# A change to a kernel

A Trainium2 kernel in raw Bass. Each change is traced through the code before it is run; then its result is given, and at the end why.

## The inputs

From the reference program:

~~~python
kernel_name = 'mk_prb_d1_jaxref_r8_8f213f'
~~~

The reference program's inputs, by name, type and shape:

~~~text
L0_attn_x: float32 [4, 1024, 128]
L0_attn_W_attn: float32 [384, 128]
L0_attn_W_proj: float32 [128, 128]
L0_attn_lora_attn_A: float32 [128, 64]
L0_attn_lora_attn_B: float32 [64, 384]
L0_attn_lora_proj_A: float32 [128, 64]
L0_attn_lora_proj_B: float32 [64, 128]
L0_attn_bn_gamma: float32 [384]
L0_attn_bn_beta: float32 [384]
L0_ffn_W_fc: float32 [512, 128]
L0_ffn_ln_w: float32 [512]
L0_ffn_ln_b: float32 [512]
L0_ffn_W_proj: float32 [128, 512]
~~~

## The kernel

This version passes the check below. Parts that the changes do not touch are left out, as marked.

~~~python
from contextlib import ExitStack
import concourse.bass as bass
from concourse import mybir
F32, F16, BF16 = mybir.dt.float32, mybir.dt.float16, mybir.dt.bfloat16
ALU = mybir.AluOpType
ACT = mybir.ActivationFunctionType
AXX = mybir.AxisListType.X
REDUCE_ABSMAX = bass.bass_isa.ReduceOp.absmax
P = 128
BATCH, T, C, R, H = 4, 1024, 128, 64, 512
TOKENS = BATCH * T
NT = TOKENS // P
GT = 4
NG = NT // GT
QT = T // P
HC = H // P
LN_EPS, BN_EPS, Q_EPS = 1e-5, 1e-5, 1e-6
XS = 16.0
# ... lines 19 to 21 left out
SLOTS = 2
MASKED = -float(2 ** 36)
ORDER = [0, 2, 4, 6, 7, 5, 3, 1]
# ... lines 25 to 30 stand in the diff
def block_kernel(nc, x_d, w_d, lora_d, out_d):
    x_v = x_d.rearrange("b (n p) c -> p (b n) c", p=P)
    out_v = out_d.rearrange("b (n p) c -> p (b n) c", p=P)
    with ExitStack() as ctx:
        def sb(name, shape, dt=F32):
            return ctx.enter_context(nc.sbuf_tensor(name, shape, dt))
        def sem(name):
            return ctx.enter_context(nc.semaphore(name))
        x_sb = sb("x_sb", [P, NT, C])
        w_sb = sb("w_sb", [P, W_COLS + N_COLS])
        lora_sb = sb("lora_sb", [R, L_END])
        ident = sb("ident", [P, P])
        ident_bf = sb("ident_bf", [P, P], BF16)
        mask_bf = sb("mask_bf", [P, P], BF16)
# ... lines 45 to 51 stand in the diff
        ln_tmp = sb("ln_tmp", [P, 3, NT])
        ln_nmean = sb("ln_nmean", [P, NT])
# ... lines 54 to 59 stand in the diff
        below = sb("below", [P, H], F16)
        wq_fc = sb("wq_fc", [P, H], F16)
        wq_pf = sb("wq_pf", [P, HC, C], F16)
        wq_pf32 = sb("wq_pf32", [P, HC, C])
        lnb_bc = sb("lnb_bc", [P, HC, P])
        lnw_abs = sb("lnw_abs", [P, 2])
        lnw_s = sb("lnw_s", [P, HC])
        ffn_scale = sb("ffn_scale", [P, 2])
        wm = sb("wm", [P, 3, C])
        wmT = sb("wmT", [P, 3 * C])
        woT = sb("woT", [P, C])
        two_proj = sb("two_proj", [P, C])
        gram = sb("gram", [P, C + 1])
# ... lines 73 to 77 left out
        amax = sb("amax", [P, 10])
        m_f = sb("m_f", [P, C + 1])
        u_f = sb("u_f", [P, C])
# ... lines 81 to 84 left out
        bias4 = sb("bias4", [P, GT, C])
        g_ring = sb("g_ring", [P, 2, GT, H])
# ... lines 87 to 91 left out
        z_hi = sb("z_hi", [P, 2, HC, GT * P], F16)
        z_lo = sb("z_lo", [P, 2, HC, GT * P], F16)
# ... lines 94 to 103 left out
        rowsum_s = sb("rowsum_s", [P, 4])
        rinv = sb("rinv", [P, 4])
        banks = ctx.enter_context(nc.psum_tensor("banks", [P, 8, 512], F32))
# ... lines 107 to 118 stand in the diff
        xn_act, xn_pool, xT_done, xhi_done, xlo_done, gram_done = (
# ... lines 120 to 125 stand in the diff
        zT_done, zhi_done, zlo_done, f_done, fout_done, fadd_done = (
            sem("zT_done"), sem("zhi_done"), sem("zlo_done"), sem("f_done"), sem("fout_done"), sem("fadd_done"))
        gram_cp, bn_z, bn_arg, bn_pow, bn_w, m_mm = (
            sem("gram_cp"), sem("bn_z"), sem("bn_arg"), sem("bn_pow"), sem("bn_w"), sem("m_mm"))
        m_abs, m_all, m_split, bias_done = sem("m_abs"), sem("m_all"), sem("m_split"), sem("bias_done")
        q_mm, qhi_done, qlo_done = sem("q_mm"), sem("qhi_done"), sem("qlo_done")
        u_mm, uhi_done, ulo_done, badd_done = sem("u_mm"), sem("uhi_done"), sem("ulo_done"), sem("badd_done")
# ... lines 133 to 138 left out
        def wait(eng, semaphore, value):
            if not isinstance(value, int) or value > 0:
                eng.wait_ge(semaphore, value)
        class Sequence:
            def __init__(self, eng, semaphore):
                self.eng, self.semaphore, self.count = eng, semaphore, 0
# ... lines 145 to 152 stand in the diff
        def tokens(n, k=1):
# ... lines 154 to 163 stand in the diff
                    sp.wait_ge(fin_done, QT * b + k + 1 + SLOTS)
                    sp.dma_start(out_v[:, row, :], x_sb[:, row, :]).then_inc(out_done, 16)
            sp.wait_ge(out_done, 16 * NT)
# ... lines 167 to 210 stand in the diff
                    pool.wait_ge(farg_done, 2 * g + half + 1)
                    seq.link(nc.gpsimd.tensor_tensor(f_r[:, u, 0, two], f_arg[:, u, 0, two], neg_half[:, 0:2], ALU.pow))
                    nc.gpsimd.tensor_tensor(f_r[:, u, 1, two], f_r[:, u, 0, two], f_arg[:, u, 1, two],
                                            ALU.mult).then_inc(fr_done, 1)
                    pool.wait_ge(fr_done, 2 * g + half + 1)
                    for t in range(2 * half, 2 if half == 0 else 3):
                        nc.gpsimd.tensor_scalar(g_ring[:, u, t, :], g_ring[:, u, t, :], f_r[:, u, 0, t:t + 1],
                                                f_r[:, u, 1, t:t + 1], ALU.mult, ALU.add).then_inc(z_pool, 1)
            def f_add(g):
                pool.wait_ge(fout_done, g + 1)
                rows = x_sb[:, GT * g:GT * (g + 1), :].rearrange("p t c -> p (t c)")
                nc.gpsimd.tensor_tensor(rows, rows, f_out[:, g % 2, :], ALU.add).then_inc(fadd_done, 1)
# ... lines 223 to 239 stand in the diff
            def exp_bias(b, k):
                n, par = QT * b + k, k % 2
                pool.wait_ge(max_done, n + 1)
                nc.gpsimd.tensor_tensor(nbias[:, par:par + 1], nmax[:, par:par + 1], amax[:, 8:9],
                                        ALU.mult).then_inc(nb_done, 1)
            def scale_sum(b, k):
                n, slot = QT * b + k, k % 4
# ... lines 247 to 258 left out
            with pool.Fori(0, BATCH - 1) as b:
                attend(b, False)
            attend(BATCH - 1, True)
# ... lines 262 to 311 stand in the diff
                nc.scalar.activation(g_ring[:, u, 3, :], g_ring[:, u, 3, :], ACT.Identity, bias=f_r[:, u, 1, 3:4],
# ... lines 313 to 342 stand in the diff
            with act.Fori(0, NG // 2) as p:
                for u in range(2):
                    g = 2 * p + u
                    act.wait_ge(q_mm, g + 1)
                    nc.scalar.activation(qT_hi[:, tokens(GT * g, GT)], banks[:, 5 + 2 * u, :], ACT.Identity,
                                         bias=amax[:, 9:10]).then_inc(qhi_done, 1)
                    act.wait_ge(u_mm, g + 1)
                    nc.scalar.activation(u_hi[:, bass.ds(GT * g, GT), :], banks[:, 6 - 6 * u, :], ACT.Copy).then_inc(uhi_done, 1)
            def exps(b, k):
                n, par, slot, width = QT * b + k, k % 2, k % 4, P * (ORDER[k] + 1)
# ... lines 353 to 384 left out
        def _(dve):
            seq = Sequence(dve, dve_seq)
            dve.sem_inc(qlo_done, SLOTS)
# ... lines 388 to 460 stand in the diff
            def f_stats(g, u):
                def stats(t):
                    dve.wait_ge(gelu_done, GT * g + t + 1)
                    seq.mark(nc.vector.bn_stats(fst[:, u, t, :], g_ring[:, u, t, :]))
                def aggregate(half):
                    for t in (2 * half, 2 * half + 1):
                        seq.mark(nc.vector.bn_aggr(f_mv[:, u, t, :], fst[:, u, t, :]))
                def arguments(half):
                    two = slice(2 * half, 2 * half + 2)
                    nc.vector.tensor_scalar(f_arg[:, u, 1, two], f_mv[:, u, two, 0], -1.0, None, ALU.mult)\
                        .then_inc(fneg_done, 1)
                    nc.vector.tensor_scalar(f_arg[:, u, 0, two], f_mv[:, u, two, 1], LN_EPS, None, ALU.add)\
                        .then_inc(farg_done, 1)
# ... lines 474 to 480 stand in the diff
                arguments(0)
                aggregate(1)
                seq.settle()
                arguments(1)
            F_STATS = 2 * GT
            def z_low(g, u):
# ... lines 487 to 497 stand in the diff
            seq.link(nc.vector.tensor_scalar(bn[:, 1, :], zb[:, :, C], 1.0 / (XS * TOKENS), None, ALU.mult))
            seq.link(nc.vector.tensor_tensor(bn[:, 2, :], bn[:, 1, :], bn[:, 1, :], ALU.mult))
            seq.link(nc.vector.scalar_tensor_tensor(bn[:, 3, :], bn[:, 0, :], 1.0 / (XS * XS * TOKENS), bn[:, 2, :],
# ... lines 501 to 506 stand in the diff
            seq.link(nc.vector.tensor_tensor(bn[:, 8, :], beta_c, bn[:, 7, :], ALU.subtract))
            seq.mark(nc.vector.tensor_tensor(bn[:, 9, 0:1], bn[:, 6, 0:1], bn[:, 6, 1:2], ALU.mult))
            nc.vector.tensor_tensor(bn[:, 10, 0:1], bn[:, 8, 0:1], bn[:, 6, 1:2], ALU.mult).then_inc(bn_w, 1)
            nc.vector.tensor_scalar(wv_scaled[:], wm[:, 2, :], bn[:, 6, 2:3], None, ALU.mult).then_inc(bn_w, 1)
# ... lines 511 to 527 stand in the diff
            seq.settle()
            seq.mark(nc.vector.reciprocal(amax[:, 6:8], amax[:, 4:6]))
            seq.mark(nc.vector.tensor_scalar(amax[:, 8:9], amax[:, 4:5], float(C) ** -0.5 / (XS * XS), None, ALU.mult))
# ... lines 531 to 535 left out
            seq.mark(nc.vector.tensor_copy(u_hi_w[:], u_f[:]))
            seq.mark(nc.vector.tensor_scalar(amax[:, 9:10], m_f[:, C:C + 1], XS, None, ALU.mult))
            seq.settle()
# ... lines 539 to 554 stand in the diff
                    g = 2 * p + u
                    dve.wait_ge(qhi_done, g + 1)
                    nc.vector.scalar_tensor_tensor(qT_lo[:, tokens(GT * g, GT)], banks[:, 5 + 2 * u, :], amax[:, 9:10],
                                                   qT_hi[:, tokens(GT * g, GT)], ALU.add, ALU.subtract).then_inc(qlo_done, 1)
# ... lines 559 to 562 left out
            def row_max(b, k):
                n, par = QT * b + k, k % 2
                dve.wait_ge(s_done, n + 1)
                nc.vector.tensor_reduce(
                    nmax[:, par:par + 1],
                    banks[:, 2 * par:2 * par + 2, :].rearrange("p a n -> p (a n)")[:, 0:P * (ORDER[k] + 1)],
                    axis=AXX, op=ALU.max, negate=True).then_inc(max_done, 1)
            def e_low(b, k):
                n, par = QT * b + k, k % 2
                dve.wait_ge(pv_done, n - 1 + SLOTS)
                for c in range(CHUNKS[k]):
                    j0, j1 = GT * c, min(GT * (c + 1), ORDER[k] + 1)
                    dve.wait_ge(ehi_done, BATCH_CHUNKS * b + CHUNK0[k] + c + 1)
                    nc.vector.scalar_tensor_tensor(eT_lo[:, par, j0:j1, :].rearrange("p j t -> p (j t)"),
                                                   banks[:, 5 + (CHUNK0[k] + c) % 2, 0:P * (j1 - j0)], ES,
                                                   eT_hi[:, par, j0:j1, :].rearrange("p j t -> p (j t)"),
                                                   ALU.mult, ALU.subtract).then_inc(elo_done, 1)
            def row_inverse(b, k):
                n, slot = QT * b + k, k % 4
                dve.wait_ge(sum_done, n + 1)
                seq.mark(nc.vector.reciprocal(rinv[:, slot:slot + 1], rowsum_s[:, slot:slot + 1]))
            def finish(b, k):
# ... lines 585 to 591 stand in the diff
            row_max(0, 0)
            row_max(0, 1)
            e_low(0, 0)
# ... lines 595 to 611 left out
            attend(BATCH - 1, True)
        @block.tensor
        def _(pe):
# ... lines 615 to 702 stand in the diff
            mm(banks[:, 7, 257:257 + C], bv_bc[:], two_proj[:], start=True, stop=False)
# ... lines 704 to 718 stand in the diff
                for u in range(2):
                    g = 2 * p + u
                    xs = tokens(GT * g, GT)
                    q_bank = banks[:, 5 + 2 * u, :]
                    pe.wait_ge(qlo_done, g - 1 + SLOTS)
                    pe.wait_ge(ulo_done, g - 1 + SLOTS)
# ... lines 725 to 727 left out
                    for t in range(GT):
                        n, to = GT * g + t, banks[:, 6 - 6 * u, tokens(t)]
                        mm(to, xT_hi[:, tokens(n)], u_hi_w[:], start=True, stop=False)
                        mm(to, xT_hi[:, tokens(n)], u_lo_w[:], start=False, stop=False)
                        last = mm(to, xT_lo[:, tokens(n)], u_hi_w[:], start=False, stop=True)
# ... lines 733 to 749 left out
            def transpose_probs(b, k):
                n, par = QT * b + k, k % 2
                pe.wait_ge(exp_done, n + 1 + SLOTS)
                for c in range(CHUNKS[k]):
                    chunk = CHUNK0[k] + c
                    pe.wait_ge(elo_done, BATCH_CHUNKS * b + chunk - 1 + SLOTS)
                    for j in range(GT * c, min(GT * (c + 1), ORDER[k] + 1)):
                        last = nc.tensor.transpose(banks[:, 5 + chunk % 2, tokens(j - GT * c)], e_ring[:, par, tokens(j)],
                                                   ident[:])
                    last.then_inc(eT_done, 1)
            def attend_values(b, k):
                n, par, blocks = QT * b + k, k % 2, ORDER[k] + 1
                pe.wait_ge(elo_done, BATCH_CHUNKS * b + CHUNK0[k] + CHUNKS[k] + SLOTS)
                pe.wait_ge(fin_done, n - 1 + SLOTS)
                to = banks[:, 4 + 3 * par, 0:C]
                for j in range(blocks):
                    vh = u_hi[:, bass.ds(QT * b + j, 1), :].rearrange("p o c -> p (o c)")
                    vl = u_lo[:, bass.ds(QT * b + j, 1), :].rearrange("p o c -> p (o c)")
                    mm(to, eT_hi[:, par, j, :], vh, start=(j == 0), stop=False)
# ... lines 769 to 774 stand in the diff
            def attend(b, last):
                for k in range(QT):
# ... lines 777 to 811 left out
~~~

## The check

Each version is built for the chip and then run in the instruction-level simulator with its race detector on. The run must end, and the outputs must be finite and agree with the reference within bounds. A version can fail by a data race, a semaphore race, a deadlock, NaN or inf, wrong values, a read of memory that it has not written, or a refusal by the build. The simulator fills memory that was never written with NaN and refuses most reads of bytes that still belong to an earlier tile.

## Change 1, to the kernel above

~~~diff
--- before.py
+++ after.py
@@ -25,6 +25,11 @@
 CHUNKS = [1 if i < GT else 2 for i in ORDER]
 CHUNK0 = [sum(CHUNKS[:k]) for k in range(QT)]
 BATCH_CHUNKS = sum(CHUNKS)
+LN_BLOCKS = [(0, 4), (4, 8), (8, 16), (16, 24), (24, 32)]
+LN_BLOCK_OF = [next(i for i, (a, b) in enumerate(LN_BLOCKS) if a <= GT * g < b) for g in range(NG)]
+XN_SLOTS = 4
+XT_BANKS = [5, 6]
+ZT_BANKS = [2, 3, 5, 6]
 W_FC, W_PF, W_QKV, W_QKVT, W_O, W_OT, W_COLS = 0, 512, 1024, 1408, 1792, 1920, 2048
 N_COLS = 2 * HC + 6
 L_AT, L_B, L_PAT, L_PB, L_END = 0, 128, 512, 640, 768
@@ -45,7 +50,7 @@
         ones = sb("ones", [P, P])
         az = sb("az", [R, 3, 3 * C])
         neg_half = sb("neg_half", [P, 2 * GT])
-        xn_ring = sb("xn_ring", [P, 2, GT, C + 1])
+        xn_ring = sb("xn_ring", [P, XN_SLOTS, GT, C + 1])
         xT_hi = sb("xT_hi", [P, TOKENS], F16)
         xT_lo = sb("xT_lo", [P, TOKENS], F16)
         ln_st = sb("ln_st", [P, NT, 6])
@@ -54,6 +59,8 @@
         ln_arg = sb("ln_arg", [P, NT])
         ln_r = sb("ln_r", [P, NT])
         ln_nb = sb("ln_nb", [P, NT])
+        table_in = sb("table_in", [P, 1])
+        table_out = sb("table_out", [P, 2])
         wabs = sb("wabs", [P, 2])
         thr = sb("thr", [P, 4])
         abs_junk = sb("abs_junk", [P, H])
@@ -107,12 +114,12 @@
         cols = w_sb[:, W_COLS:W_COLS + N_COLS]
         lnw_c, lnb_c = cols[:, 0:HC], cols[:, HC:2 * HC]
         gamma_c, beta_c = cols[:, 2 * HC:2 * HC + 3], cols[:, 2 * HC + 3:2 * HC + 6]
-        x_in = [sem(f"x_in{k}") for k in range(4)]
+        x_in = [sem(f"x_in{k}") for k in range(len(LN_BLOCKS))]
         wfc_in, w_in, lora_in = sem("wfc_in"), sem("w_in"), sem("lora_in")
         consts = sem("consts")
         dve_seq = sem("dve_seq")
         pool_seq = sem("pool_seq")
-        wabs_done, thr_sum = sem("wabs_done"), sem("thr_sum")
+        wabs_done, thr_sum, table_ready = sem("wabs_done"), sem("thr_sum"), sem("table_ready")
         wq_fc_done, wq_pf_done = sem("wq_fc_done"), sem("wq_pf_done")
         ln_stats_done, ln_nmean_done, fneg_done = sem("ln_stats_done"), sem("ln_nmean_done"), sem("fneg_done")
         ln_arg_done, ln_nb_done = sem("ln_arg_done"), sem("ln_nb_done")
@@ -120,6 +127,7 @@
             sem("xn_act"), sem("xn_pool"), sem("xT_done"), sem("xhi_done"), sem("xlo_done"), sem("gram_done"))
         prep_mm, prep_wm, woT_done, two_mm, two_done = (
             sem("prep_mm"), sem("prep_wm"), sem("woT_done"), sem("two_mm"), sem("two_done"))
+        pf32_done, lnb_done = sem("pf32_done"), sem("lnb_done")
         lnw_red, lnw_all, lnw_done = sem("lnw_red"), sem("lnw_all"), sem("lnw_done")
         h_done, gelu_done, farg_done = sem("h_done"), sem("gelu_done"), sem("farg_done")
         fr_done, z_pool, z_act = sem("fr_done"), sem("z_pool"), sem("z_act")
@@ -145,8 +153,8 @@
             def mark(self, instruction):
                 instruction.then_inc(self.semaphore, 1)
                 self.count = self.count + 1
-            def settle(self):
-                self.eng.wait_ge(self.semaphore, self.count)
+            def settle(self, running=0):
+                self.eng.wait_ge(self.semaphore, self.count - running)
             def link(self, instruction):
                 self.mark(instruction)
                 self.settle()
@@ -154,10 +162,11 @@
             return bass.ds(n * P, k * P)
         @block.sync
         def _(sp):
-            for k in range(4):
-                if k == 1:
+            for k, (first, end) in enumerate(LN_BLOCKS):
+                if k == 3:
                     sp.dma_start(w_sb[:, W_FC:W_PF], w_d[:, W_FC:W_PF]).then_inc(wfc_in, 16)
-                sp.dma_start(x_sb[:, 8 * k:8 * k + 8, :], x_v[:, 8 * k:8 * k + 8, :]).then_inc(x_in[k], 16)
+                sp.dma_start(x_sb[:, first:end, :], x_v[:, first:end, :]).then_inc(x_in[k], 16)
+            sp.dma_start(w_sb[:, W_PF:], w_d[:, W_PF:]).then_inc(w_in, 16)
             with sp.Fori(0, BATCH) as b:
                 for k in range(QT):
                     row = bass.ds(QT * b + ORDER[k], 1)
@@ -167,44 +176,49 @@
         @block.gpsimd
         def _(pool):
             seq = Sequence(pool, pool_seq)
-            nc.gpsimd.memset(ones[:], 1.0).then_inc(consts, 1)
+            pool.sem_inc(fadd_done, SLOTS)
+            nc.gpsimd.memset(table_in[:], 0.0).then_inc(table_ready, 1)
             seq.mark(nc.gpsimd.memset(neg_half[:], -0.5))
             seq.mark(nc.gpsimd.memset(ident[:], 0.0))
-            seq.mark(nc.gpsimd.memset(ident_bf[:], 0.0))
-            seq.mark(nc.gpsimd.memset(mask_bf[:], 0.0))
-            seq.mark(nc.gpsimd.memset(az[:], 0.0))
             seq.settle()
             nc.gpsimd.affine_select(out=ident[:], in_=ident[:], compare_op=ALU.not_equal, fill=1.0,
                                     base=0, pattern=[[-1, P]], channel_multiplier=1).then_inc(consts, 1)
             nc.gpsimd.memset(xn_ring[:, :, :, C:C + 1], 1.0).then_inc(consts, 1)
+            nc.gpsimd.memset(ones[:], 1.0).then_inc(consts, 1)
+            seq.mark(nc.gpsimd.memset(ident_bf[:], 0.0))
+            seq.mark(nc.gpsimd.memset(mask_bf[:], 0.0))
+            def ln_norm(k):
+                first, end = LN_BLOCKS[k]
+                block_tiles = slice(first, end)
+                pool.wait_ge(ln_arg_done, k + 1)
+                seq.link(nc.gpsimd.tensor_tensor(ln_r[:, block_tiles], ln_arg[:, block_tiles], neg_half[:, 0:end - first], ALU.pow))
+                nc.gpsimd.tensor_tensor(ln_nb[:, block_tiles], ln_nmean[:, block_tiles], ln_r[:, block_tiles],
+                                        ALU.mult).then_inc(ln_nb_done, 1)
+                pool.wait_ge(ln_nb_done, k + 1)
+                for g in range(first // GT, end // GT):
+                    wait(pool, gram_done, g + 1 - XN_SLOTS)
+                    n = GT * g + GT - 1
+                    nc.gpsimd.tensor_scalar(xn_ring[:, g % XN_SLOTS, GT - 1, 0:C], x_sb[:, n, :], ln_r[:, n:n + 1],
+                                            ln_nb[:, n:n + 1], ALU.mult, ALU.add).then_inc(xn_pool, 1)
+            ln_norm(0)
+            ln_norm(1)
+            seq.mark(nc.gpsimd.memset(az[:], 0.0))
+            ln_norm(2)
+            seq.settle()
+            pool.wait_ge(lora_in, 16)
+            for m in range(3):
+                spread = az[:, m, :].rearrange("r (i three) -> r i three", three=3)[:, :, m]
+                nc.gpsimd.tensor_copy(spread, lora_sb[:, L_AT:L_AT + C]).then_inc(consts, 1)
+            ln_norm(3)
+            pool.wait_ge(lnw_red, 1)
+            nc.gpsimd.partition_all_reduce(lnw_abs[:, 1:2], lnw_abs[:, 0:1], P, REDUCE_ABSMAX).then_inc(lnw_all, 1)
+            ln_norm(4)
             nc.gpsimd.affine_select(out=ident_bf[:], in_=ident_bf[:], compare_op=ALU.not_equal, fill=1.0,
                                     base=0, pattern=[[-1, P]], channel_multiplier=1).then_inc(consts, 1)
             nc.gpsimd.affine_select(out=mask_bf[:], in_=mask_bf[:], compare_op=ALU.is_ge, fill=MASKED,
                                     base=0, pattern=[[-1, P]], channel_multiplier=1).then_inc(consts, 1)
-            pool.wait_ge(lora_in, 16)
-            for m in range(3):
-                spread = az[:, m, :].rearrange("r (i three) -> r i three", three=3)[:, :, m]
-                nc.gpsimd.tensor_copy(spread, lora_sb[:, L_AT:L_AT + C]).then_inc(consts, 1)
-            def ln_norm(p):
-                eight = slice(8 * p, 8 * p + 8)
-                pool.wait_ge(ln_arg_done, p + 1)
-                seq.link(nc.gpsimd.tensor_tensor(ln_r[:, eight], ln_arg[:, eight], neg_half[:], ALU.pow))
-                nc.gpsimd.tensor_tensor(ln_nb[:, eight], ln_nmean[:, eight], ln_r[:, eight],
-                                        ALU.mult).then_inc(ln_nb_done, 1)
-                pool.wait_ge(ln_nb_done, p + 1)
-                for u in range(2):
-                    g = 2 * p + u
-                    wait(pool, gram_done, g - 1)
-                    for t in range(2, GT):
-                        n = GT * g + t
-                        nc.gpsimd.tensor_scalar(xn_ring[:, u, t, 0:C], x_sb[:, n, :], ln_r[:, n:n + 1],
-                                                ln_nb[:, n:n + 1], ALU.mult, ALU.add).then_inc(xn_pool, 1)
-            ln_norm(0)
-            ln_norm(1)
-            ln_norm(2)
-            pool.wait_ge(lnw_red, 1)
-            nc.gpsimd.partition_all_reduce(lnw_abs[:, 1:2], lnw_abs[:, 0:1], P, REDUCE_ABSMAX).then_inc(lnw_all, 1)
-            ln_norm(3)
+            pool.wait_ge(w_in, 16)
+            nc.gpsimd.tensor_copy(lnb_bc[:], lnb_c.unsqueeze(2).broadcast_to([P, HC, P])).then_inc(lnb_done, 1)
             def normalise(g, u):
                 for half in range(2):
                     two = slice(2 * half, 2 * half + 2)
@@ -223,17 +237,19 @@
             for g in range(NG):
                 normalise(g, g % 2)
                 if g == 0:
+                    pool.wait_ge(wq_pf_done, 1)
+                    nc.gpsimd.tensor_copy(wq_pf32[:], wq_pf[:]).then_inc(pf32_done, 1)
                     pool.wait_ge(bn_arg, 1)
                     nc.gpsimd.tensor_tensor(bn[:, 5, :], bn[:, 4, :], neg_half[:, 0:3], ALU.pow).then_inc(bn_pow, 1)
-                if g == 2:
-                    pool.wait_ge(m_abs, 1)
+                if g == 3:
+                    pool.wait_ge(m_abs, 2)
                     nc.gpsimd.partition_all_reduce(amax[:, 2:4], amax[:, 0:2], P, REDUCE_ABSMAX).then_inc(m_all, 1)
-                if g >= 2:
-                    f_add(g - 2)
-            f_add(NG - 2)
-            f_add(NG - 1)
+                if g >= 3:
+                    f_add(g - 3)
+            for g in range(NG - 3, NG):
+                f_add(g)
             with pool.Fori(0, NG) as g:
-                pool.wait_ge(fadd_done, g + 1)
+                pool.wait_ge(fadd_done, g + 1 + SLOTS)
                 pool.wait_ge(bias_done, GT)
                 nc.gpsimd.tensor_tensor(x_sb[:, bass.ds(GT * g, GT), :], x_sb[:, bass.ds(GT * g, GT), :], bias4[:],
                                         ALU.add).then_inc(badd_done, 1)
@@ -262,50 +278,64 @@
         @block.scalar
         def _(act):
             act.dma_start(lora_sb[:], lora_d[:, :]).then_inc(lora_in, 16)
-            act.dma_start(w_sb[:, W_PF:], w_d[:, W_PF:]).then_inc(w_in, 16)
             act.sem_inc(exp_done, SLOTS)
-            act.wait_ge(wfc_in, 16)
-            nc.scalar.activation(abs_junk[:], w_sb[:, W_FC:W_FC + H], ACT.Abs, accum_out=wabs[:, 0:1]).then_inc(wabs_done, 1)
-            act.wait_ge(w_in, 16)
-            act.wait_ge(wabs_done, 1)
-            nc.scalar.activation(abs_junk[:], w_sb[:, W_PF:W_PF + H], ACT.Abs, accum_out=wabs[:, 1:2]).then_inc(wabs_done, 1)
-            def ln_norm(g, u):
-                act.wait_ge(ln_nb_done, g // 2 + 1)
-                wait(act, gram_done, g - 1)
-                for t in range(2):
+            act.wait_ge(table_ready, 1)
+            nc.scalar.activation(table_out[:, 0:1], table_in[:], ACT.Gelu).then_inc(table_ready, 1)
+            def weight_sum(k, col, arrived):
+                act.wait_ge(arrived, 16)
+                wait(act, wabs_done, k)
+                nc.scalar.activation(abs_junk[:], w_sb[:, col:col + H], ACT.Abs, accum_out=wabs[:, k:k + 1]).then_inc(wabs_done, 1)
+            def ln_norm(g):
+                act.wait_ge(ln_nb_done, LN_BLOCK_OF[g] + 1)
+                wait(act, gram_done, g + 1 - XN_SLOTS)
+                for t in range(GT - 1):
                     n = GT * g + t
-                    nc.scalar.activation(xn_ring[:, u, t, 0:C], x_sb[:, n, :], ACT.Identity,
+                    nc.scalar.activation(xn_ring[:, g % XN_SLOTS, t, 0:C], x_sb[:, n, :], ACT.Identity,
                                          bias=ln_nb[:, n:n + 1], scale=ln_r[:, n:n + 1]).then_inc(xn_act, 1)
-            def x_hi(g, u):
+            def x_hi(g):
                 act.wait_ge(xT_done, g + 1)
-                nc.scalar.activation(xT_hi[:, tokens(GT * g, GT)], banks[:, 5 + u, :], ACT.Copy).then_inc(xhi_done, 1)
-            ln_norm(0, 0)
-            for g in range(1, NG):
-                ln_norm(g, g % 2)
-                x_hi(g - 1, (g - 1) % 2)
-                if g == 4:
-                    act.wait_ge(prep_mm, 3)
-                    nc.scalar.activation(wmT[:], banks[:, 0, 0:3 * C], ACT.Copy).then_inc(prep_wm, 1)
-                    nc.scalar.activation(wm[:].rearrange("p j c -> p (j c)"), banks[:, 1, 0:3 * C], ACT.Copy).then_inc(prep_wm, 1)
-                    nc.scalar.activation(woT[:], banks[:, 2, 0:C], ACT.Copy).then_inc(woT_done, 1)
-            x_hi(NG - 1, 1)
+                nc.scalar.activation(xT_hi[:, tokens(GT * g, GT)], banks[:, XT_BANKS[g % 2], :], ACT.Copy).then_inc(xhi_done, 1)
+            def gelu(g, u, t):
+                act.wait_ge(h_done, GT * g + t + 1)
+                if t == 0:
+                    wait(act, zT_done, HC * (g - 1))
+                nc.scalar.activation(g_ring[:, u, t, :], banks[:, t % 2, :], ACT.Gelu, scale=1.0 / XS).then_inc(gelu_done, 1)
+            ln_norm(0)
+            ln_norm(1)
+            x_hi(0)
+            ln_norm(2)
+            x_hi(1)
+            weight_sum(0, W_FC, wfc_in)
+            ln_norm(3)
+            x_hi(2)
+            ln_norm(4)
+            x_hi(3)
+            weight_sum(1, W_PF, w_in)
+            ln_norm(5)
+            x_hi(4)
+            act.wait_ge(prep_mm, 2)
+            nc.scalar.activation(wmT[:], banks[:, 2, 0:3 * C], ACT.Copy).then_inc(prep_wm, 1)
+            nc.scalar.activation(woT[:], banks[:, 3, 0:C], ACT.Copy).then_inc(woT_done, 1)
+            ln_norm(6)
+            x_hi(5)
+            ln_norm(7)
+            gelu(0, 0, 0)
+            x_hi(6)
+            gelu(0, 0, 1)
+            x_hi(7)
+            gelu(0, 0, 2)
+            gelu(0, 0, 3)
+            act.wait_ge(prep_mm, 3)
+            nc.scalar.activation(wm[:].rearrange("p j c -> p (j c)"), banks[:, 4, 0:3 * C], ACT.Copy).then_inc(prep_wm, 1)
             act.wait_ge(two_mm, 1)
-            nc.scalar.activation(two_proj[:], banks[:, 4, 0:C], ACT.Copy).then_inc(two_done, 1)
-            def gelus(g, u):
-                for t in range(GT):
-                    n = GT * g + t
-                    act.wait_ge(h_done, n + 1)
-                    if t == 0:
-                        wait(act, zT_done, HC * (g - 1))
-                    nc.scalar.activation(g_ring[:, u, t, :], banks[:, t % 2, :], ACT.Gelu,
-                                         scale=1.0 / XS).then_inc(gelu_done, 1)
+            nc.scalar.activation(two_proj[:], banks[:, 3, 0:C], ACT.Copy).then_inc(two_done, 1)
             def z_high(g, u):
                 for c in range(HC):
                     act.wait_ge(zT_done, HC * g + c + 1)
                     if c == 0:
                         wait(act, f_done, g - 1)
                         act.wait_ge(lnw_done, 1)
-                    nc.scalar.activation(z_hi[:, u, c, :], banks[:, 2 + c % 2, :], ACT.Copy,
+                    nc.scalar.activation(z_hi[:, u, c, :], banks[:, ZT_BANKS[c], :], ACT.Copy,
                                          scale=lnw_s[:, c:c + 1]).then_inc(zhi_done, 1)
             def z_norm(g, u):
                 act.wait_ge(fr_done, 2 * g + 2)
@@ -313,30 +343,30 @@
                                      scale=f_r[:, u, 0, 3:4]).then_inc(z_act, 1)
             def f_scaled(g, u):
                 act.wait_ge(f_done, g + 1)
-                wait(act, fadd_done, g - 1)
+                act.wait_ge(fadd_done, g - 1 + SLOTS)
                 nc.scalar.activation(f_out[:, u, :], banks[:, 4, :], ACT.Copy, scale=ffn_scale[:, 0:1]).then_inc(fout_done, 1)
-            gelus(0, 0)
-            z_norm(0, 0)
-            gelus(1, 1)
-            z_high(0, 0)
-            z_norm(1, 1)
-            gelus(2, 0)
-            z_high(1, 1)
-            z_norm(2, 0)
-            act.wait_ge(m_mm, 1)
-            for t in range(GT):
-                nc.scalar.activation(bias4[:, t, :], banks[:, 7, 257:257 + C], ACT.Copy).then_inc(bias_done, 1)
-            f_scaled(0, 0)
             def ffn_step(g, u):
-                gelus(g, u)
+                gelu(g, u, 0)
+                gelu(g, u, 1)
+                if not isinstance(g, int) or g >= 3:
+                    f_scaled(g - 3, 1 - u)
+                gelu(g, u, 2)
+                gelu(g, u, 3)
                 z_high(g - 1, 1 - u)
                 z_norm(g, u)
-                f_scaled(g - 2, u)
+            z_norm(0, 0)
+            ffn_step(1, 1)
+            ffn_step(2, 0)
             with act.Fori(1, 3) as p:
                 ffn_step(2 * p + 1, 1)
                 ffn_step(2 * p + 2, 0)
             ffn_step(7, 1)
+            f_scaled(5, 1)
+            act.wait_ge(m_abs, 2)
+            for t in range(GT):
+                nc.scalar.activation(bias4[:, t, :], banks[:, 7, 257:257 + C], ACT.Copy).then_inc(bias_done, 1)
             z_high(7, 1)
+            nc.scalar.activation(table_out[:, 1:2], table_in[:], ACT.Exp).then_inc(table_ready, 1)
             f_scaled(6, 0)
             f_scaled(7, 1)
             act.wait_ge(m_split, 1)
@@ -388,73 +418,67 @@
             dve.sem_inc(ulo_done, SLOTS)
             dve.sem_inc(fin_done, SLOTS)
             dve.sem_inc(elo_done, SLOTS)
-            def ln_stats(p, step):
-                for n in (8 * p + 2 * step, 8 * p + 2 * step + 1):
-                    nc.vector.bn_stats(ln_st[:, n, :], x_sb[:, n, :]).then_inc(ln_stats_done, 1)
-            def ln_moments(p, step):
-                eight = slice(8 * p, 8 * p + 8)
-                diff, total, mean2 = ln_tmp[:, 0, eight], ln_tmp[:, 1, eight], ln_tmp[:, 2, eight]
+            def ln_stats(n):
+                nc.vector.bn_stats(ln_st[:, n, :], x_sb[:, n, :]).then_inc(ln_stats_done, 1)
+            def ln_moments(k, step):
+                first, end = LN_BLOCKS[k]
+                at = slice(first, end)
+                diff, total, mean2 = ln_tmp[:, 0, at], ln_tmp[:, 1, at], ln_tmp[:, 2, at]
                 if step == 0:
-                    dve.wait_ge(ln_stats_done, 8 * (p + 1))
-                    seq.mark(nc.vector.tensor_tensor(diff, ln_st[:, eight, 1], ln_st[:, eight, 4], ALU.subtract))
-                    seq.mark(nc.vector.tensor_tensor(total, ln_st[:, eight, 2], ln_st[:, eight, 5], ALU.add))
-                    seq.mark(nc.vector.tensor_tensor(mean2, ln_st[:, eight, 1], ln_st[:, eight, 4], ALU.add))
+                    dve.wait_ge(ln_stats_done, end)
+                    seq.mark(nc.vector.tensor_tensor(diff, ln_st[:, at, 1], ln_st[:, at, 4], ALU.subtract))
+                    seq.mark(nc.vector.tensor_tensor(total, ln_st[:, at, 2], ln_st[:, at, 5], ALU.add))
+                    seq.mark(nc.vector.tensor_tensor(mean2, ln_st[:, at, 1], ln_st[:, at, 4], ALU.add))
                 if step == 1:
                     seq.settle()
                     seq.mark(nc.vector.tensor_tensor(diff, diff, diff, ALU.mult))
-                    nc.vector.tensor_scalar(ln_nmean[:, eight], mean2, -0.5, None, ALU.mult).then_inc(ln_nmean_done, 1)
+                    nc.vector.tensor_scalar(ln_nmean[:, at], mean2, -0.5, None, ALU.mult).then_inc(ln_nmean_done, 1)
                 if step == 2:
                     seq.settle()
                     seq.mark(nc.vector.scalar_tensor_tensor(total, diff, C / 4.0, total, ALU.mult, ALU.add))
                 if step == 3:
                     seq.settle()
-                    nc.vector.tensor_scalar(ln_arg[:, eight], total, 1.0 / (C * XS * XS), LN_EPS / (XS * XS),
+                    nc.vector.tensor_scalar(ln_arg[:, at], total, 1.0 / (C * XS * XS), LN_EPS / (XS * XS),
                                             ALU.mult, ALU.add).then_inc(ln_arg_done, 1)
             def x_low(g):
                 dve.wait_ge(xhi_done, g + 1)
-                nc.vector.tensor_tensor(xT_lo[:, tokens(GT * g, GT)], banks[:, 5 + g % 2, :],
+                nc.vector.tensor_tensor(xT_lo[:, tokens(GT * g, GT)], banks[:, XT_BANKS[g % 2], :],
                                         xT_hi[:, tokens(GT * g, GT)], ALU.subtract).then_inc(xlo_done, 1)
             def threshold(k):
                 dve.wait_ge(thr_sum, k + 1)
-                seq.link(nc.vector.tensor_scalar(thr[:, 2 * k:2 * k + 1], banks[:, 4 - k, 0:1], 0.5 / (H * C), 0.5 * Q_EPS,
+                seq.link(nc.vector.tensor_scalar(thr[:, 2 * k:2 * k + 1], banks[:, 4 - 2 * k, 0:1], 0.5 / (H * C), 0.5 * Q_EPS,
                                                  ALU.mult, ALU.add))
                 seq.link(nc.vector.tensor_scalar(thr[:, 2 * k + 1:2 * k + 2], thr[:, 2 * k:2 * k + 1], -1.0, None, ALU.mult))
             def quantise(k, src, dst):
                 seq.link(nc.vector.tensor_scalar(below[:], src, thr[:, 2 * k + 1:2 * k + 2], None, ALU.is_lt))
                 return nc.vector.scalar_tensor_tensor(dst, src, thr[:, 2 * k:2 * k + 1], below[:], ALU.is_gt, ALU.subtract)
-            for p in range(4):
-                dve.wait_ge(x_in[p], 16)
+            for k, (first, end) in enumerate(LN_BLOCKS):
+                dve.wait_ge(x_in[k], 16)
+                for n in range(first, end):
+                    ln_stats(n)
                 for step in range(4):
-                    ln_stats(p, step)
-                    if p > 1:
-                        ln_moments(p - 1, step)
-                if p == 0:
-                    for step in range(4):
-                        ln_moments(0, step)
-                if p == 1:
+                    ln_moments(k, step)
+                if k == 2:
+                    x_low(0)
+                    x_low(1)
                     threshold(0)
                     quantise(0, w_sb[:, W_FC:W_FC + H], wq_fc[:]).then_inc(wq_fc_done, 1)
+                if k == 3:
+                    x_low(2)
                     dve.wait_ge(w_in, 16)
                     nc.vector.tensor_reduce(lnw_abs[:, 0:1], lnw_c, axis=AXX, op=ALU.max,
                                             apply_absolute_value=True).then_inc(lnw_red, 1)
-                if p >= 2:
-                    x_low(2 * p - 4)
-                    x_low(2 * p - 3)
-            for step in range(4):
-                ln_moments(3, step)
+            x_low(3)
+            x_low(4)
             threshold(1)
-            seq.mark(quantise(1, w_sb[:, W_PF:W_PF + H], wq_pf32[:].rearrange("p k c -> p (k c)")))
-            x_low(4)
-            seq.settle()
-            nc.vector.tensor_copy(wq_pf[:], wq_pf32[:]).then_inc(wq_pf_done, 1)
+            quantise(1, w_sb[:, W_PF:W_PF + H], wq_pf[:].rearrange("p k c -> p (k c)")).then_inc(wq_pf_done, 1)
+            x_low(5)
             dve.wait_ge(lnw_all, 1)
             seq.link(nc.vector.tensor_scalar(ffn_scale[:, 0:1], lnw_abs[:, 1:2], 1.0 / ZS, 1e-30, ALU.mult, ALU.max))
             seq.mark(nc.vector.reciprocal(ffn_scale[:, 1:2], ffn_scale[:, 0:1]))
-            x_low(5)
+            x_low(6)
             seq.settle()
             nc.vector.tensor_scalar(lnw_s[:], lnw_c, ffn_scale[:, 1:2], None, ALU.mult).then_inc(lnw_done, 1)
-            seq.mark(nc.vector.tensor_copy(lnb_bc[:], lnb_c.unsqueeze(2).broadcast_to([P, HC, P])))
-            x_low(6)
             x_low(7)
             dve.wait_ge(gram_done, NG)
             nc.vector.tensor_copy(gram[:], banks[:, 7, 0:C + 1]).then_inc(gram_cp, 1)
@@ -474,7 +498,7 @@
                 stats(0)
                 stats(1)
                 stats(2)
-                seq.settle()
+                seq.settle(1)
                 stats(3)
                 aggregate(0)
                 seq.settle()
@@ -487,11 +511,12 @@
                 wait(dve, f_done, g - 1)
                 for c in range(HC):
                     dve.wait_ge(zhi_done, HC * g + c + 1)
-                    nc.vector.scalar_tensor_tensor(z_lo[:, u, c, :], banks[:, 2 + c % 2, :], lnw_s[:, c:c + 1],
+                    nc.vector.scalar_tensor_tensor(z_lo[:, u, c, :], banks[:, ZT_BANKS[c], :], lnw_s[:, c:c + 1],
                                                    z_hi[:, u, c, :], ALU.mult, ALU.subtract).then_inc(zlo_done, 1)
             f_stats(0, 0)
             dve.wait_ge(bn_z, 1)
-            zb = banks[:, 5, 0:3 * (C + 1)].rearrange("p (j c) -> p j c", j=3)
+            dve.wait_ge(prep_wm, 2)
+            zb = banks[:, 7, 0:3 * (C + 1)].rearrange("p (j c) -> p j c", j=3)
             for j in range(3):
                 seq.link(nc.vector.tensor_tensor_reduce(out=bn_prod[:], in0=zb[:, j, 0:C], in1=wm[:, j, :], scale=1.0, scalar=0.0,
                                                         op0=ALU.mult, op1=ALU.add, accum_out=bn[:, 0, j:j + 1]))
@@ -501,6 +526,7 @@
                                                     ALU.mult, ALU.subtract))
             nc.vector.tensor_scalar(bn[:, 4, :], bn[:, 3, :], 0.0, BN_EPS, ALU.max, ALU.add).then_inc(bn_arg, 1)
             f_stats(1, 1)
+            z_low(0, 0)
             dve.wait_ge(bn_pow, 1)
             seq.link(nc.vector.tensor_tensor(bn[:, 6, :], gamma_c, bn[:, 5, :], ALU.mult))
             seq.link(nc.vector.tensor_tensor(bn[:, 7, :], bn[:, 1, :], bn[:, 6, :], ALU.mult))
@@ -511,17 +537,24 @@
             nc.vector.tensor_copy(bv_bc[:], bn[:, 8, 2:3].broadcast_to([P, P])).then_inc(bn_w, 1)
             seq.settle()
             nc.vector.tensor_scalar(wq_scaled[:], wm[:, 0, :], bn[:, 9, 0:1], None, ALU.mult).then_inc(bn_w, 1)
-            z_low(0, 0)
+            f_stats(2, 0)
+            z_low(1, 1)
             dve.wait_ge(m_mm, 1)
             seq.mark(nc.vector.tensor_copy(m_f[:], banks[:, 7, 0:C + 1]))
             seq.mark(nc.vector.tensor_copy(u_f[:], banks[:, 7, C + 1:2 * C + 1]))
             seq.settle()
-            seq.mark(nc.vector.tensor_reduce(amax[:, 0:1], m_f[:], axis=AXX, op=ALU.max, apply_absolute_value=True))
-            seq.mark(nc.vector.tensor_reduce(amax[:, 1:2], u_f[:], axis=AXX, op=ALU.max, apply_absolute_value=True))
-            seq.settle()
-            nc.vector.tensor_copy(amax[:, 0:2], amax[:, 0:2]).then_inc(m_abs, 1)
-            f_stats(2, 0)
-            z_low(1, 1)
+            nc.vector.tensor_reduce(amax[:, 0:1], m_f[:], axis=AXX, op=ALU.max, apply_absolute_value=True).then_inc(m_abs, 1)
+            nc.vector.tensor_reduce(amax[:, 1:2], u_f[:], axis=AXX, op=ALU.max, apply_absolute_value=True).then_inc(m_abs, 1)
+            start = seq.count
+            with dve.Fori(1, 3) as p:
+                seq.count = start + 2 * F_STATS * (p - 1)
+                f_stats(2 * p + 1, 1)
+                z_low(2 * p, 0)
+                f_stats(2 * p + 2, 0)
+                z_low(2 * p + 1, 1)
+            seq.count = start + 4 * F_STATS
+            f_stats(7, 1)
+            z_low(6, 0)
             dve.wait_ge(m_all, 1)
             seq.mark(nc.vector.tensor_scalar(amax[:, 4:5], amax[:, 2:3], 1.0, 1.0 / MS, ALU.max, ALU.mult))
             seq.mark(nc.vector.tensor_scalar(amax[:, 5:6], amax[:, 3:4], 1e-30, 1.0 / MS, ALU.max, ALU.mult))
@@ -539,16 +572,6 @@
             seq.mark(nc.vector.tensor_scalar(amax[:, 7:8], amax[:, 7:8], XS * ES, None, ALU.mult))
             seq.link(nc.vector.tensor_tensor(m_lo[:], m_f[:, 0:C], m_hi[:], ALU.subtract))
             nc.vector.tensor_tensor(u_lo_w[:], u_f[:], u_hi_w[:], ALU.subtract).then_inc(m_split, 1)
-            start = seq.count
-            with dve.Fori(1, 3) as p:
-                seq.count = start + 2 * F_STATS * (p - 1)
-                f_stats(2 * p + 1, 1)
-                z_low(2 * p, 0)
-                f_stats(2 * p + 2, 0)
-                z_low(2 * p + 1, 1)
-            seq.count = start + 4 * F_STATS
-            f_stats(7, 1)
-            z_low(6, 0)
             z_low(7, 1)
             with dve.Fori(0, NG // 2) as p:
                 for u in range(2):
@@ -585,7 +608,7 @@
                 n, slot = QT * b + k, k % 4
                 seq.settle()
                 dve.wait_ge(pv_done, n + 1 + SLOTS)
-                dve.wait_ge(badd_done, NG)
+                dve.wait_ge(badd_done, 2 * (b + 1))
                 row = x_sb[:, bass.ds(QT * b + ORDER[k], 1), :].rearrange("p o c -> p (o c)")
                 nc.vector.scalar_tensor_tensor(row, banks[:, 4 + 3 * (k % 2), 0:C], rinv[:, slot:slot + 1], row,
                                                ALU.mult, ALU.add).then_inc(fin_done, 1)
@@ -615,88 +638,92 @@
             mm = nc.tensor.matmul
             pe.sem_inc(eT_done, SLOTS)
             pe.sem_inc(pv_done, SLOTS)
-            pe.wait_ge(consts, 1)
-            pe.wait_ge(wabs_done, 1)
-            mm(banks[:, 4, 0:1], ones[:], wabs[:, 0:1], start=True, stop=True).then_inc(thr_sum, 1)
-            def ln_products(g, u, first):
-                pe.wait_ge(xn_act, 2 * (g + 1))
-                pe.wait_ge(xn_pool, 2 * (g + 1))
+            def ln_products(g):
+                slot = g % XN_SLOTS
+                pe.wait_ge(xn_act, (GT - 1) * (g + 1))
+                pe.wait_ge(xn_pool, g + 1)
                 wait(pe, xlo_done, g - 1)
                 for t in range(GT):
-                    last = nc.tensor.transpose(banks[:, 5 + u, tokens(t)], xn_ring[:, u, t, 0:C], ident[:])
+                    last = nc.tensor.transpose(banks[:, XT_BANKS[g % 2], tokens(t)], xn_ring[:, slot, t, 0:C], ident[:])
                 last.then_inc(xT_done, 1)
                 for t in range(GT):
-                    last = mm(banks[:, 7, 0:C + 1], xn_ring[:, u, t, 0:C], xn_ring[:, u, t, :], start=(first and t == 0),
-                              stop=(isinstance(g, int) and g == NG - 1 and t == GT - 1))
+                    last = mm(banks[:, 7, 0:C + 1], xn_ring[:, slot, t, 0:C], xn_ring[:, slot, t, :],
+                              start=(g == 0 and t == 0), stop=(g == NG - 1 and t == GT - 1))
                 last.then_inc(gram_done, 1)
-            pe.wait_ge(w_in, 16)
-            pe.wait_ge(consts, 8)
-            pe.wait_ge(lora_in, 16)
-            for m in range(3):
-                mm(banks[:, 0, 0:3 * C], lora_sb[:, L_B + C * m:L_B + C * (m + 1)], az[:, m, :], start=(m == 0), stop=False)
-            mm(banks[:, 0, 0:3 * C], ident[:], w_sb[:, W_QKVT:W_QKVT + 3 * C], start=False, stop=True).then_inc(prep_mm, 1)
-            for j in range(3):
-                to = banks[:, 1, C * j:C * (j + 1)]
-                for m in range(3):
-                    mm(to, az[:, m, C * j:C * (j + 1)], lora_sb[:, L_B + C * m:L_B + C * (m + 1)], start=(m == 0), stop=False)
-                last = mm(to, ident[:], w_sb[:, W_QKV + C * j:W_QKV + C * (j + 1)], start=False, stop=True)
-            last.then_inc(prep_mm, 1)
-            mm(banks[:, 2, 0:C], lora_sb[:, L_PB:L_PB + C], lora_sb[:, L_PAT:L_PAT + C], start=True, stop=False)
-            mm(banks[:, 2, 0:C], ident[:], w_sb[:, W_OT:W_OT + C], start=False, stop=True).then_inc(prep_mm, 1)
-            pe.wait_ge(wabs_done, 2)
-            mm(banks[:, 3, 0:1], ones[:], wabs[:, 1:2], start=True, stop=True).then_inc(thr_sum, 1)
-            for g in range(NG):
-                ln_products(g, g % 2, g == 0)
-            pe.wait_ge(woT_done, 1)
-            pe.wait_ge(wq_fc_done, 1)
-            mm(banks[:, 4, 0:C], w_sb[:, W_O:W_O + C], woT[:], start=True, stop=True).then_inc(two_mm, 1)
-            pe.wait_ge(wq_fc_done, 1)
-            def ffn_up(g):
-                for t in range(GT):
+            def ffn_up(g, tiles):
+                for t in tiles:
                     n = GT * g + t
                     wait(pe, gelu_done, n - 1)
                     mm(banks[:, t % 2, :], xT_hi[:, tokens(n)], wq_fc[:], start=True, stop=False)
                     mm(banks[:, t % 2, :], xT_lo[:, tokens(n)], wq_fc[:], start=False, stop=True).then_inc(h_done, 1)
-            def z_transposes(g, u, chunks):
-                for c in chunks:
-                    if c == 0:
-                        pe.wait_ge(z_pool, 3 * (g + 1))
-                        pe.wait_ge(z_act, g + 1)
-                    wait(pe, zlo_done, HC * g + c - 1)
+            pe.wait_ge(consts, 3)
+            ln_products(0)
+            ln_products(1)
+            ln_products(2)
+            pe.wait_ge(wabs_done, 1)
+            mm(banks[:, 4, 0:1], ones[:], wabs[:, 0:1], start=True, stop=True).then_inc(thr_sum, 1)
+            ln_products(3)
+            ln_products(4)
+            pe.wait_ge(w_in, 16)
+            pe.wait_ge(lora_in, 16)
+            pe.wait_ge(consts, 6)
+            for m in range(3):
+                mm(banks[:, 2, 0:3 * C], lora_sb[:, L_B + C * m:L_B + C * (m + 1)], az[:, m, :], start=(m == 0), stop=False)
+            mm(banks[:, 2, 0:3 * C], ident[:], w_sb[:, W_QKVT:W_QKVT + 3 * C], start=False, stop=True).then_inc(prep_mm, 1)
+            mm(banks[:, 3, 0:C], lora_sb[:, L_PB:L_PB + C], lora_sb[:, L_PAT:L_PAT + C], start=True, stop=False)
+            mm(banks[:, 3, 0:C], ident[:], w_sb[:, W_OT:W_OT + C], start=False, stop=True).then_inc(prep_mm, 1)
+            ln_products(5)
+            pe.wait_ge(wabs_done, 2)
+            pe.wait_ge(prep_wm, 1)
+            mm(banks[:, 2, 0:1], ones[:], wabs[:, 1:2], start=True, stop=True).then_inc(thr_sum, 1)
+            ln_products(6)
+            pe.wait_ge(wq_fc_done, 1)
+            ffn_up(0, (0, 1))
+            ln_products(7)
+            for j in range(3):
+                last = nc.tensor.transpose(banks[:, 4, tokens(j)], wmT[:, tokens(j)], ident[:])
+            last.then_inc(prep_mm, 1)
+            ffn_up(0, (2, 3))
+            pe.wait_ge(woT_done, 1)
+            mm(banks[:, 3, 0:C], w_sb[:, W_O:W_O + C], woT[:], start=True, stop=True).then_inc(two_mm, 1)
+            ffn_up(1, (0, 1))
+            pe.wait_ge(gram_cp, 1)
+            for j in range(3):
+                last = mm(banks[:, 7, (C + 1) * j:(C + 1) * (j + 1)], wmT[:, C * j:C * (j + 1)], gram[:], start=True, stop=True)
+            last.then_inc(bn_z, 1)
+            pe.wait_ge(xlo_done, NG)
+            def z_transposes(g, u):
+                pe.wait_ge(z_pool, 3 * (g + 1))
+                pe.wait_ge(z_act, g + 1)
+                for c in range(HC):
+                    wait(pe, zlo_done, HC * (g - 1) + c + 1)
                     for t in range(GT):
-                        last = nc.tensor.transpose(banks[:, 2 + c % 2, tokens(t)], g_ring[:, u, t, tokens(c)], ident[:])
+                        last = nc.tensor.transpose(banks[:, ZT_BANKS[c], tokens(t)], g_ring[:, u, t, tokens(c)], ident[:])
                     last.then_inc(zT_done, 1)
-            def ffn_down(g, u, tiles):
-                for t in tiles:
-                    if t == 0:
-                        pe.wait_ge(zlo_done, HC * (g + 1))
-                        wait(pe, fout_done, g)
+            def ffn_down(g, u):
+                pe.wait_ge(zlo_done, HC * (g + 1))
+                wait(pe, fout_done, g)
+                for t in range(GT):
                     for c in range(HC):
                         mm(banks[:, 4, tokens(t)], z_hi[:, u, c, tokens(t)], wq_pf[:, c, :], start=(c == 0), stop=False)
                         last = mm(banks[:, 4, tokens(t)], z_lo[:, u, c, tokens(t)], wq_pf[:, c, :],
                                   start=False, stop=(c == HC - 1))
-                    if t == GT - 1:
-                        last.then_inc(f_done, 1)
+                last.then_inc(f_done, 1)
             def ffn_step(g, u):
-                ffn_up(g)
-                z_transposes(g - 1, 1 - u, (0, 1))
-                ffn_down(g - 2, u, (0, 1))
-                z_transposes(g - 1, 1 - u, (2,))
-                ffn_down(g - 2, u, (2,))
-                z_transposes(g - 1, 1 - u, (3,))
-                ffn_down(g - 2, u, (3,))
-            pe.wait_ge(xlo_done, NG)
+                ffn_up(g, (2, 3))
+                z_transposes(g - 1, 1 - u)
+                ffn_up(g + 1, (0, 1))
+                ffn_down(g - 2, u)
+            ffn_up(1, (2, 3))
+            pe.wait_ge(two_done, 1)
             pe.wait_ge(prep_wm, 2)
-            ffn_up(0)
-            pe.wait_ge(gram_cp, 1)
-            for j in range(3):
-                last = mm(banks[:, 5, (C + 1) * j:(C + 1) * (j + 1)], wmT[:, C * j:C * (j + 1)], gram[:], start=True, stop=True)
-            last.then_inc(bn_z, 1)
-            ffn_up(1)
-            pe.wait_ge(two_done, 1)
             pe.wait_ge(wq_pf_done, 1)
-            z_transposes(0, 0, range(HC))
+            z_transposes(0, 0)
+            ffn_up(2, (0, 1))
+            ffn_step(2, 0)
             pe.wait_ge(bn_w, 4)
+            pe.wait_ge(pf32_done, 1)
+            pe.wait_ge(lnb_done, 1)
             mm(banks[:, 7, 0:C], wq_scaled[:], wm[:, 1, :], start=True, stop=True)
             mm(banks[:, 7, C:C + 1], wm[:, 1, :], bn[:, 10, 0:1], start=True, stop=True)
             mm(banks[:, 7, C + 1:2 * C + 1], wv_scaled[:], two_proj[:], start=True, stop=True)
@@ -704,15 +731,15 @@
             for c in range(HC):
                 last = mm(banks[:, 7, 257:257 + C], lnb_bc[:, c, :], wq_pf32[:, c, :], start=False, stop=(c == HC - 1))
             last.then_inc(m_mm, 1)
-            ffn_step(2, 0)
             with pe.Fori(1, 3) as p:
                 ffn_step(2 * p + 1, 1)
                 ffn_step(2 * p + 2, 0)
-            ffn_step(7, 1)
-            z_transposes(7, 1, (0, 1))
-            ffn_down(6, 0, range(GT))
-            z_transposes(7, 1, (2, 3))
-            ffn_down(7, 1, range(GT))
+            ffn_up(7, (2, 3))
+            z_transposes(6, 0)
+            ffn_down(5, 1)
+            z_transposes(7, 1)
+            ffn_down(6, 0)
+            ffn_down(7, 1)
             pe.wait_ge(m_split, 1)
             pe.wait_ge(bias_done, GT)
             with pe.Fori(0, NG // 2) as p:
@@ -769,6 +796,7 @@
                     mm(to, eT_hi[:, par, j, :], vl, start=False, stop=False)
                     last = mm(to, eT_lo[:, par, j, :], vh, start=False, stop=(j == blocks - 1))
                 last.then_inc(pv_done, 1)
+            pe.wait_ge(consts, 8)
             scores(0, 0)
             scores(0, 1)
             transpose_probs(0, 0)
~~~

### Trace

1. The diff, in order.
- Constants: five `LN_BLOCKS`, `LN_BLOCK_OF`, four xn slots, `XT_BANKS`, `ZT_BANKS`.
- `xn_ring` doubles; `table_in`, `table_out`, `table_ready`, `pf32_done` and `lnb_done` are new; `x_in` has five members.
- `settle(running)` subtracts a count.
- Sync: five x loads, and both weight loads.
- Pool: `consts` order, `ln_norm` per block, `lnb_bc`, `wq_pf32`, `f_add` lagging by 3, `fadd_done` pre-raised by 2.
- ACT: x_hi, weight sums and gelus interleaved; `f_scaled` lags by 3.
- DVE: block statistics, threshold bank `4 - 2 * k`, `m_abs` counted to 2, the M scaling moved after the loop, `badd_done` wait per batch.
- PE: new prologue on banks 2, 3, 4; z transposes on four banks; bn_z on bank 7; `wm` by transpose.

2. Do the `consts` counts match? Increments: ident 1, xn_ring column 2, ones 3, three az copies 4 to 6, ident_bf 7, mask_bf 8. PE waits 3 before using ident, the ring's column and ones; 6 before az; 8 before `scores`. The memsets before the selects are settled by the first `seq.settle()` and by the links in `ln_norm`. The az memset is settled before its copies. All closed.

3. LayerNorm ring. `LN_BLOCK_OF` = [0,1,2,2,3,3,4,4]. Group 0 uses slot 0 with no wait. Group 4 reuses slot 0 and waits `gram_done` 1, so group 0's transposes and products are over. Group 7 waits 4. ACT writes three tiles, Pool one; PE waits `xn_act` 3(g+1) and `xn_pool` g+1. `neg_half[:, 0:end - first]` is at most 8 wide, its exact size. DVE waits `ln_stats_done` for `end`: 4, 8, 16, 24, 32, each after its own `x_in`.

4. Can the prologue hang? PE `ln_products(2)` waits `xlo_done` 1; DVE gives it at k=2 after that block's moments, and needs `x_hi(0)`, which ACT does after `ln_norm(1)`. DVE's `x_low(1)` needs `x_hi(1)`, which follows ACT `ln_norm(2)`, whose `ln_arg_done` 3 is already given. `threshold(0)` needs the bank 4 sum, after `weight_sum(0)`. ACT's `prep_mm` 2 comes after `ln_products(4)`, which needs `x_low(2)`, at k=3. `ln_products(5)` and `(6)` need `x_low(3)` and `(4)`, both before `threshold(1)`; that threshold needs the sum issued after `ln_products(5)`. ACT's `gelu(0,0,0)` needs `h_done` 1, issued after `ln_products(6)`, whose group ACT has already normalised. `x_low(6)` then follows `x_hi(6)`. No cycle here.

5. PSUM in the prologue, where an unordered pair on one bank would be an error by the Trainium skill's PSUM page. Bank 2: QKVT product, ACT reads wmT (`prep_wm` 1, awaited by PE), threshold sum, DVE reads it, `wq_pf_done` awaited before z. Bank 3: woT read (`woT_done`), then two_proj, `two_done` awaited before z. Bank 4: threshold 0 read before `wq_fc_done`, which PE awaits before the wm transposes; ACT's copy of those ends at `prep_wm` 2, awaited before z and `ffn_down(0)`. Banks 5 and 6: `xlo_done` NG. Bank 7: `gram_cp` awaited before bn_z; 3·129 = 387 columns fit one bank; DVE waits `bn_z` and `prep_wm` 2 for wm; PE writes the bank again only after `bn_w` 4, emitted behind those reads. The three bn_z matmuls each start and stop, so bit clearing loses nothing.

6. Is `wm` by transpose the same matrix? The removed form was az^T·B + W; wmT is B^T·az + W^T, whose 128-column blocks transpose to the former, given that the QKVT columns hold the transposed blocks, as the two removed products already presumed.

7. ffn_up reads. `ffn_up(0, (0, 1))` reads xT_lo of group 0; `ln_products(6)` has awaited `xlo_done` 5. `ffn_up(1, ...)` reads group 1, also covered. Tile 2 waits `gelu_done` 1 for bank 0, tile 3 waits 2.

8. Does the FFN pipeline hang or overwrite? Step 3: ACT gelus n=12, 13 (h from PE's `ffn_step(2)`), `f_scaled(0, 0)` waits `f_done` 1, which ended PE step 2, and `fadd_done` 1, satisfied by the initial 2. PE step 3 transposes z(2) with `zlo_done` 4+c+1, then `ffn_down(1)` waits `fout_done` 1. Step 5: `f_scaled(2)` waits `fadd_done` 3, `f_add(0)`, which Pool runs at g=3. Step 7: `f_scaled(4)` needs 5, `f_add(2)` at Pool g=5. Tail: `f_scaled(6)` needs 7, `f_add(4)` at g=7; `f_scaled(7)` needs 8, `f_add(5)`. Parities agree: g-3 uses `1 - u`. `gelu(g, u, 0)` awaits zT of g-2, so the reused g_ring half is free. `z_high` and `z_low` of g await `f_done` g-1, so the z half is free.

9. The M work. PE issues it after `ffn_step(2)`, with `bn_w` 4, `pf32_done` and `lnb_done`. DVE reaches `bn_pow` after `z_low(0)`, and Pool answers after `bn_arg`, emitted before `f_stats(1)`. Pool copies `wq_pf` after `wq_pf_done`. `m_mm` is awaited by DVE after `z_low(1)`, which needs zT(1) from PE step 2, ahead of the M products. Pool's `m_abs` 2 follows `normalise(3)`, fed by the DVE loop after m_abs. ACT reads bank 7 only after `m_abs` 2, hence after DVE's settled copies; PE waits `bias_done` before reuse.

10. Does `settle(1)` let an aggregate read early? After three stats it waits for two; `aggregate(0)` reads tiles 0 and 1 only. The Trainium skill states that VectorE is strict FIFO, so the two counted are tiles 0 and 1. `aggregate(1)` follows a full settle. Marks per f_stats are 4+4 = 8 = `F_STATS`, so the loop counts hold: 32 over groups 3 to 6.

11. Is `badd_done` 2(b+1) enough? Batch b holds tiles 8b to 8b+7, groups 2b and 2b+1, so Pool's first 2(b+1) additions cover it. Pool's wait `g + 1 + SLOTS` accounts for the initial 2.

12. `table_ready`: ACT waits 1 from the memset, and its own increments come later. `table_in` is written before both reads. Banks 5 and 6 reach the q phase after `ffn_down(7)` awaited `zlo_done` 32. `xn_ring` grows by 4128 bytes; the total cannot be formed from the printed lines, though the visible buffers are far below the limit.

13. Forecast: no fault found. The riskiest access is the reuse of bank 4 for the wm transposes and then `ffn_down(0)`; `pe.wait_ge(wq_fc_done, 1)` and `pe.wait_ge(prep_wm, 2)` close it. The residue of doubt lies in the left-out attention lines.

Verdict before the run: it passes the check (chance of passing: 84 in 100).

### Result

The version passed the check.

## Why change 1 passed

A near version failed with a data race:

~~~text
RaceCondition: Single-core race (core 0)
READ(wm) without proper synchronization with prior op WRITE(wm) which is Activation instruction #43, but this READ is only synchronized with Activation instructions through #42.
Prior Instruction I-570 : ACT Activation wait:S[prep_mm]>=3 out=[dt.float32@wm_set:[[384, 128], [1, 384]]] in=[dt.float32@banks_set+2048:[[4096, 128], [1, 384]], 0, 1, 0] func=ActivationFunctionType.Copy  update:S[prep_wm]++1
[cut]
~~~

From that version to this one:

~~~diff
--- before.py
+++ after.py
@@ -358,7 +358,4 @@
             ffn_step(1, 1)
             ffn_step(2, 0)
-            act.wait_ge(m_mm, 1)
-            for t in range(GT):
-                nc.scalar.activation(bias4[:, t, :], banks[:, 7, 257:257 + C], ACT.Copy).then_inc(bias_done, 1)
             with act.Fori(1, 3) as p:
                 ffn_step(2 * p + 1, 1)
@@ -366,4 +363,7 @@
             ffn_step(7, 1)
             f_scaled(5, 1)
+            act.wait_ge(m_abs, 2)
+            for t in range(GT):
+                nc.scalar.activation(bias4[:, t, :], banks[:, 7, 257:257 + C], ACT.Copy).then_inc(bias_done, 1)
             z_high(7, 1)
             nc.scalar.activation(table_out[:, 1:2], table_in[:], ACT.Exp).then_inc(table_ready, 1)
@@ -516,4 +516,5 @@
             f_stats(0, 0)
             dve.wait_ge(bn_z, 1)
+            dve.wait_ge(prep_wm, 2)
             zb = banks[:, 7, 0:3 * (C + 1)].rearrange("p (j c) -> p j c", j=3)
             for j in range(3):
~~~

The place most easily broken is `wm`. Change 1 moves its copy on ACT out of the early prologue: it now follows `act.wait_ge(prep_mm, 3)`, after `gelu(0, 0, 3)`. DVE reads `wm[:, j, :]` in the `tensor_tensor_reduce` right after `bn_z`. `bn_z` is raised by the last of PE's products of `wmT` and `gram`; PE waits `prep_wm` 2 later, after `ffn_up(1, (2, 3))`, so `bn_z` carries nothing about the second `prep_wm` increment. `f_stats(0, 0)` waits on the gelus, which ACT issues before the copy. The added `dve.wait_ge(prep_wm, 2)` closes this: ACT raises `prep_wm` once for `wmT` and once for `wm`.

The near version lacks that line. Its message names the unsynchronized WRITE, an ACT Copy waiting `prep_mm` 3 and raising `prep_wm`, and a READ of `wm` ordered only through the Activation instruction before it; the message as printed does not name the reader, but only DVE's reduce fits: PE's read of `wm` follows its own wait for `prep_wm` 2, and DVE's later reads of `wm` follow `f_stats(1, 1)`, whose gelus ACT issues after the copy. In the kernel before the change, PE waited `prep_wm` 2 ahead of `bn_z`, so `bn_z` implied it.

The two versions also differ in where `bias4` is copied and on what wait. The message does not concern that. The deciding rule, that a cross-engine read needs a wait covering the write, comes from the message and the kernel's semaphores.

On a chip. No chip run of this version is shown, and a pass in the simulator leaves that open.

The trace in hindsight. The forecast was right. Step 5 decided it: "DVE waits `bn_z` and `prep_wm` 2 for wm" is the line whose absence failed the near version. The last step called bank 4's reuse the riskiest access, closed by `pe.wait_ge(wq_fc_done, 1)` and `pe.wait_ge(prep_wm, 2)`; those waits hold, but the near version's run shows the DVE read of `wm` as the one that broke.

Recounted and sound: `consts` 3, 6, 8; 3·129 = 387; 8 marks per `f_stats`, 32 over groups 3 to 6; growth of `xn_ring` 2·4·129·4 = 4128 bytes; `badd_done` 2(b+1). The pass settles the open doubt about the left-out attention lines in the simulator only.

To carry over. When a change moves a producer's copy later on its engine, check each reader on every other engine for a wait that covers that copy's own increment; here `bn_z` no longer implied the second `prep_wm`.
